# A change to a kernel

A Trainium2 kernel in raw Bass. Each change is traced through the code before it is run; then its result is given, and at the end why.

## The inputs

The reference program's inputs, by name, type and shape:

~~~text
x: float32 [128, 64, 128]
ctx_1024: float32 [128, 64, 128]
L0_xattn_Wk_w: float32 [128, 128]
L0_xattn_Wk_b: float32 [128]
L0_xattn_Wq_w: float32 [128, 128]
L0_xattn_Wq_b: float32 [128]
L0_xattn_Wv_w: float32 [128, 128]
L0_xattn_Wv_b: float32 [128]
L0_xattn_Wo_w: float32 [128, 128]
L0_xattn_Wo_b: float32 [128]
L0_ffn_qweights: int32 [6, 128, 128]
L0_ffn_scales: float32 [6, 128, 8]
L0_ffn_biases: float32 [6, 128]
L0_ffn_lora_a: float32 [6, 32, 128]
L0_ffn_lora_b: float32 [6, 128, 32]
L0_ffn_ln_gamma: float32 [3, 128]
L0_ffn_ln_beta: float32 [3, 128]
~~~

## The kernel

This version passes the check below. Parts that the changes do not touch are left out, as marked.

~~~python
from contextlib import ExitStack
import concourse.bass as bass
from concourse import mybir
F32 = mybir.dt.float32
F16 = mybir.dt.float16
BF16 = mybir.dt.bfloat16
I32 = mybir.dt.int32
ALU = mybir.AluOpType
ACT = mybir.ActivationFunctionType
AX_X = mybir.AxisListType.X
BATCH, SEQ, D = 128, 64, 128
HEADS = 16
DH = D // HEADS
TOKENS = BATCH * SEQ
P = 128
TILE = P
CHUNK = 512
TPC = CHUNK // TILE
NCHUNK = TOKENS // CHUNK
PPC = CHUNK // (2 * SEQ)
GROUPS = 4
SLOTS = HEADS // GROUPS
TERMS = 4
GROUP = 16
NSC = D // GROUP
RANK = 32
NLIN = 6
NBLK = 3
EPS = 1e-5
SCALE = 1.0 / (DH ** 0.5)
STACK_DMAS = TERMS * SLOTS + TERMS
ROW_BQ, ROW_BK, ROW_BV, ROW_BO = 0, 1, 2, 3
ROW_BL = 4
ROW_GAMMA = ROW_BL + NLIN
ROW_BETA = ROW_GAMMA + NBLK
NROWS = ROW_BETA + NBLK
BIAS_ROWS = [ROW_BV, ROW_BO, ROW_BL, ROW_BL + 2, ROW_BL + 4]
STAGES = 8
EARLY = {13: (0,), 14: (1, 2), 16: (3, 4)}
FIRST_STEP = 5
def build(nc, x, ctx_in, wk, bk, wq, bq, wv, bv, wo, bo, qw, qs, qb, la, lb, gamma, beta, out):
    x_t = x.rearrange("b s d -> (b s) d").rearrange("(c t p) d -> c p t d", t=TPC, p=P)
    ctx_t = ctx_in.rearrange("b s d -> (b s) d").rearrange("(c t p) d -> c p t d", t=TPC, p=P)
    out_t = out.rearrange("b s d -> (b s) d").rearrange("(c t p) d -> c p t d", t=TPC, p=P)
    x_pt = x.rearrange("b s d -> (b s) d").rearrange("(c t p) d -> p c t d", t=TPC, p=P)
    parts_dram = nc.dram_tensor("qk_parts", [NCHUNK, 2, 2, P, CHUNK], F16, kind="Internal").ap()
    with ExitStack() as es:
        def sb(name, shape, dt=F32):
            return es.enter_context(nc.sbuf_tensor(name, shape, dt))
        def ps(name, shape, dt=F32):
            return es.enter_context(nc.psum_tensor(name, shape, dt))
        def sem(name):
            return es.enter_context(nc.semaphore(name))
        ident = sb("ident", [P, P])
        ident_bf = sb("ident_bf", [P, P], BF16)
        neg_ident = sb("neg_ident", [P, P], F16)
        minus_half = sb("minus_half", [P, 2 * TPC])
        w_in = {k: sb("w_in_" + k, [P, P]) for k in "qkvo"}
        rows = sb("rows", [NROWS, P])
        rows_h = sb("rows_h", [NROWS, P])
# ... lines 61 to 64 left out
        w_t = {k: sb("w_t_" + k, [P, P]) for k in "qkv"}
        wo_split = sb("wo_split", [P, 2, 2, P])
        wo_t = sb("wo_t", [P, 2, 2, P])
        cols = sb("cols", [P, NROWS])
        cols_h = sb("cols_h", [P, NROWS])
        row_mid = sb("row_mid", [NROWS, P], BF16)
        row_r1 = sb("row_r1", [NROWS, P])
        row_r2 = sb("row_r2", [NROWS, P])
        bias3 = sb("bias3", [P, P], BF16)
        pick = sb("pick", [P, NROWS], BF16)
        pick_a = sb("pick_a", [P, NROWS])
        pick_row = sb("pick_row", [P, len(BIAS_ROWS), P], BF16)
# ... lines 77 to 80 left out
        x_all = sb("x_all", [P, NCHUNK, TPC, D])
        ctx_sb = [sb(f"ctx_sb{i}", [P, TPC, D]) for i in range(2)]
# ... lines 83 to 93 left out
        q_stack = [sb(f"q_stack{i}", [P, GROUPS, SLOTS, CHUNK], F16) for i in range(2)]
        v_diag = [sb(f"v_diag{i}", [P, PPC * HEADS * 32]) for i in range(2)]
# ... lines 96 to 113 left out
        work1 = ps("work1", [P, CHUNK])
        bank = [score_ps[0][:, 0:CHUNK], score_ps[0][:, CHUNK:], score_ps[1][:, 0:CHUNK], score_ps[1][:, CHUNK:],
                att_ps[:, :], wo_ps[:, :], work0[:, :], work1[:, :]]
        s_wload = sem("s_wload")
        s_fload = sem("s_fload")
        s_const = sem("s_const")
        s_cast = sem("s_cast")
        s_wperm = sem("s_wperm")
        s_split = sem("s_split")
        s_tr = sem("s_tr")
        s_wready = sem("s_wready")
        s_pick = sem("s_pick")
# ... lines 126 to 129 left out
        s_weff = sem("s_weff")
        s_lint_ps = sem("s_lint_ps")
        s_lint = sem("s_lint")
        s_xin = [sem(f"s_xin{i}") for i in range(3)]
        s_ctxin = [sem(f"s_ctxin{i}") for i in range(2)]
        s_aggr = sem("s_aggr")
        s_bn = sem("s_bn")
        s_stats = sem("s_stats")
        s_rstd = sem("s_rstd")
# ... lines 139 to 174 left out
        def live(c):
            return not isinstance(c, int) or 0 <= c < NCHUNK
        def some(count):
            return not isinstance(count, int) or count > 0
        def query0(pair, b):
            return 256 * (pair // 2) + SEQ * (pair % 2) + TILE * b
# ... lines 181 to 190 left out
        def steps(eng, body):
            for t in range(FIRST_STEP, 8):
                body(t, t % 2)
            with eng.Fori(4, 8) as i:
                body(2 * i, 0)
                body(2 * i + 1, 1)
            for t in range(16, NCHUNK + STAGES - 1):
                body(t, t % 2)
        def first_layer_bank(v, t):
            return bank[6] if isinstance(t, int) and t == 2 else bank[3 - v]
        def transpose_bank(v, t):
            return bank[3] if isinstance(t, int) and t < FIRST_STEP else (None, bank[5], bank[4], bank[3])[v]
        def second_layer_bank(v, t):
            return bank[6] if isinstance(t, int) and t < FIRST_STEP else (None, bank[4], bank[3], bank[6])[v]
        block = es.enter_context(nc.Block())
        @block.sync
        def _(sp):
            for k, src in (("q", wq), ("k", wk)):
                sp.dma_start(w_in[k][:, :], src).then_inc(s_wload, 16)
            for r, src in ((ROW_BQ, bq), (ROW_BK, bk), (ROW_BV, bv), (ROW_BO, bo)):
                sp.dma_start(rows[r:r + 1, :], src.rearrange("(a n) -> a n", a=1)).then_inc(s_wload, 16)
            sp.dma_start(rows[ROW_BL:ROW_BL + NLIN, :], qb).then_inc(s_wload, 16)
            sp.dma_start(rows[ROW_GAMMA:ROW_GAMMA + NBLK, :], gamma).then_inc(s_wload, 16)
            sp.dma_start(rows[ROW_BETA:ROW_BETA + NBLK, :], beta).then_inc(s_wload, 16)
            for k, src in (("v", wv), ("o", wo)):
                sp.dma_start(w_in[k][:, :], src).then_inc(s_wload, 16)
            def chunk(c, par, half):
                if isinstance(c, int) and c == -2:
                    sp.dma_start(x_all[:, 2:, :, :], x_pt[:, 2:, :, :]).then_inc(s_xin[2], 16)
                    sp.dma_start(qw_in[:, :, :], qw.rearrange("l o d -> o l d")).then_inc(s_fload, 16)
                    sp.dma_start(qs_in[:, :, :], qs.rearrange("l o s -> o l s")).then_inc(s_fload, 16)
                    la_rows = la.rearrange("l r d -> (l r) d")
                    sp.dma_start(la_in[0][:, :], la_rows[0:P, :]).then_inc(s_fload, 16)
                    sp.dma_start(la_in[1][:, :], la_rows[P:, :]).then_inc(s_fload, 16)
                    sp.dma_start(lb_in[:, :, :], lb.rearrange("l o r -> o l r")).then_inc(s_fload, 16)
                if live(c + 4):
                    if live(c + 2):
                        sp.wait_ge(s_ctx_ps, c + 3)
                    sp.dma_start(ctx_sb[par][:, :, :], ctx_t[c + 4]).then_inc(s_ctxin[par], 16)
                if live(c + 2):
                    sp.wait_ge(s_q_lo, c + 3)
                    sp.dma_start(parts_dram[c + 2, 0].rearrange("l f t -> f l t"),
                                 parts[par][:, 0, :, :]).then_inc(s_q_out, 16)
                    if live(c):
                        sp.wait_ge(s_scores, PPC * (c + 1))
                    sp.wait_ge(s_k_lo, c + 3)
                    sp.dma_start(parts_dram[c + 2, 1].rearrange("l f t -> f l t"),
                                 parts[par][:, 1, :, :]).then_inc(s_k_out, 16)
                    sp.wait_ge(s_q_out, 16 * (c + 3))
                    for t in range(TERMS):
                        src = parts_dram[c + 2, 0, t % 2].rearrange("(g s j) t -> s j g t", g=GROUPS, s=SLOTS)
                        for s in range(SLOTS):
                            r = 32 * t + DH * s
                            sp.dma_start(q_stack[par][r:r + DH, :, s, :], src[s]).then_inc(s_stack[par], 16)
                    sp.wait_ge(s_k_out, 16 * (c + 3))
                    for t in range(TERMS):
                        sp.dma_start(k_stack[par][32 * t:32 * t + 32, :, :],
                                     parts_dram[c + 2, 1, t // 2].rearrange("(g r) t -> r g t", g=GROUPS)
                                     ).then_inc(s_stack[par], 16)
            sp.dma_start(x_all[:, 0, :, :], x_t[0]).then_inc(s_xin[0], 16)
            sp.dma_start(ctx_sb[0][:, :, :], ctx_t[0]).then_inc(s_ctxin[0], 16)
            sp.dma_start(x_all[:, 1, :, :], x_t[1]).then_inc(s_xin[1], 16)
            def step(t, par):
                k = t - 7
                if live(k):
                    sp.wait_ge(p_out, k + 1)
                    sp.dma_start(out_t[k], x_all[:, k, :, :]).then_inc(s_store, 16)
            chunks(sp, chunk, step)
            steps(sp, step)
            sp.wait_ge(s_store, 16 * NCHUNK)
        @block.gpsimd
        def _(pool):
            nc.gpsimd.memset(ident[:, :], 0.0).then_inc(s_const, 1)
            pool.wait_ge(s_const, 1)
            nc.gpsimd.affine_select(out=ident[:, :], in_=ident[:, :], compare_op=ALU.not_equal, fill=1.0, base=0,
                                    pattern=[[-1, P]], channel_multiplier=1).then_inc(s_const, 1)
            nc.gpsimd.memset(minus_half[:, :], -0.5).then_inc(s_const, 1)
            nc.gpsimd.memset(bias3[:, :], 0.0).then_inc(s_const, 1)
            nc.gpsimd.memset(wo_split[:, :, :, :], 0.0).then_inc(s_const, 1)
            for i in range(2):
                nc.gpsimd.memset(q_stack[i][:, :, :, :].bitcast(F32), 0.0).then_inc(s_const, 1)
            for i in range(2):
                nc.gpsimd.memset(v_diag[i][:, :], 0.0).then_inc(s_const, 1)
            def chunk(c, par, half):
                for p in range(PPC):
                    n = PPC * c + p
                    mc = c - (p == 0)
                    if live(mc):
                        m = n - 1
                        pool.wait_ge(s_rz, m + 1)
                        e = probs[(p - 1) % 4]
                        nc.gpsimd.tensor_tensor(e[:, :, :], e[:, :, :],
                                                rz[(p - 1) % 4][:, :].unsqueeze(1).broadcast_to([P, HEADS, SEQ]),
                                                ALU.mult).then_inc(s_probs, 1)
                    if p == 1 and live(c + 3):
                        pool.wait_ge(s_stats, c + 4)
                        if some(c + 3):
                            pool.wait_ge(s_xln, c + 3)
                        nc.gpsimd.tensor_tensor(rstd[:, :], veps[:, :], minus_half[:, 0:TPC], ALU.pow).then_inc(s_rstd, 1)
                        pool.wait_ge(s_rstd, c + 4)
                        nc.gpsimd.tensor_tensor(nmr[:, :], negmean[:, :], rstd[:, :], ALU.mult).then_inc(s_nmr, 1)
            def norm_scales(b, lo, hi, count):
                pool.wait_ge(p_st[b], count)
                nc.gpsimd.tensor_tensor(rs2[b][:, lo:hi], ve2[b][:, lo:hi], minus_half[:, lo:hi],
                                        ALU.pow).then_inc(p_rs[b], 1)
                pool.wait_ge(p_rs[b], count)
                nc.gpsimd.tensor_tensor(nmr2[b][:, lo:hi], nm2[b][:, lo:hi], rs2[b][:, lo:hi],
                                        ALU.mult).then_inc(p_nmr[b], 1)
            def step(t, par):
                if live(t) or live(t - 6):
                    if live(t - 7):
                        pool.wait_ge(p_z[3], t - 6)
                    norm_scales(0, 0 if live(t) else TPC, 2 * TPC if live(t - 6) else TPC, t + 1)
                if live(t - 4) or live(t - 2):
                    if live(t - 5):
                        pool.wait_ge(p_z[2], t - 4)
                    if live(t - 3):
                        pool.wait_ge(p_z[1], t - 2)
                    norm_scales(1, 0 if live(t - 4) else TPC, 2 * TPC if live(t - 2) else TPC, t - 1)
                if live(t):
                    if some(t - 1):
                        pool.wait_ge(p_zt[0], t - 1)
                    nc.gpsimd.tensor_tensor(z[0][par][:, :, :], x_all[:, t, :, :],
                                            rs2[0][:, 0:TPC].unsqueeze(2).broadcast_to([P, TPC, D]),
                                            ALU.mult).then_inc(p_z0, 1)
                    pool.wait_ge(p_nmr[0], t + 1)
                    pool.wait_ge(p_z0, t + 1)
                    nc.gpsimd.tensor_tensor(z[0][par][:, :, :], z[0][par][:, :, :],
                                            nmr2[0][:, 0:TPC].unsqueeze(2).broadcast_to([P, TPC, D]),
                                            ALU.add).then_inc(p_z[0], 1)
            chunks(pool, chunk, step)
            steps(pool, step)
        @block.vector
        def _(dve):
            dve.wait_ge(s_const, 2)
            nc.vector.tensor_copy(ident_bf[:, :], ident[:, :]).then_inc(s_cast, 1)
            nc.vector.tensor_scalar(neg_ident[:, :], ident[:, :], -1.0, None, ALU.mult).then_inc(s_cast, 1)
            nc.vector.tensor_tensor(pick_a[:, :], ident[:, 0:NROWS], ident[:, 32:32 + NROWS], ALU.add).then_inc(s_pick, 1)
            dve.wait_ge(s_pick, 1)
            nc.vector.tensor_tensor(pick[:, :], pick_a[:, :], ident[:, 64:64 + NROWS], ALU.add).then_inc(s_pick, 1)
            dve.wait_ge(s_pick, 2)
            for i, r in enumerate(BIAS_ROWS):
                nc.vector.tensor_copy(pick_row[:, i, :], pick[:, r:r + 1].broadcast_to([P, P])).then_inc(s_pick, 1)
            dve.wait_ge(s_wload, 16 * 11)
            dve.wait_ge(s_const, 5)
            wo_cols = w_in["o"][:, :].rearrange("p (j o u) -> p o u j", o=2, u=8)
            for o in range(2):
                for b in range(2):
                    dst = wo_split[:, o, b, :].rearrange("p (u b j) -> p b u j", u=8, b=2)
                    nc.vector.tensor_copy(dst[:, b], wo_cols[:, o]).then_inc(s_wperm, 1)
            nc.vector.tensor_copy(rows_h[:, :].rearrange("p (h j) -> p h j", j=DH),
                                  rows[:, :].rearrange("p (j h) -> p h j", j=DH)).then_inc(s_wperm, 1)
            nc.vector.tensor_copy(bias3[0:NROWS, :], rows[:, :]).then_inc(s_split, 1)
            dve.wait_ge(s_split, 1)
            nc.vector.tensor_tensor(row_r1[:, :], rows[:, :], bias3[0:NROWS, :], ALU.subtract).then_inc(s_split, 1)
            dve.wait_ge(s_split, 2)
            nc.vector.tensor_copy(bias3[32:32 + NROWS, :], row_r1[:, :]).then_inc(s_split, 1)
            nc.vector.tensor_copy(row_mid[:, :], row_r1[:, :]).then_inc(s_split, 1)
            dve.wait_ge(s_split, 4)
            nc.vector.tensor_tensor(row_r2[:, :], row_r1[:, :], row_mid[:, :],
                                    ALU.subtract).then_inc(s_split, 1)
            dve.wait_ge(s_split, 5)
            nc.vector.tensor_copy(bias3[64:64 + NROWS, :], row_r2[:, :]).then_inc(s_split, 1)
            def feed_forward_weights():
                dve.wait_ge(s_fload, 16 * 5)
                nc.vector.tensor_scalar(w_deq[:, :, :], qw_in[:, :, :], 1.0 / 7.5, -1.0, ALU.mult,
                                        ALU.add).then_inc(s_deq, 1)
                dve.wait_ge(s_deq, 1)
                nc.vector.tensor_tensor(
                    w_deq[:, :, :].rearrange("p l (s e) -> p (l s) e", e=GROUP),
                    w_deq[:, :, :].rearrange("p l (s e) -> p (l s) e", e=GROUP),
                    qs_in[:, :, :].rearrange("p l s -> p (l s)").unsqueeze(2).broadcast_to([P, NLIN * NSC, GROUP]),
                    ALU.mult).then_inc(s_deq, 1)
                dve.wait_ge(s_lbt_ps, 2)
                nc.vector.tensor_copy(lb_t[0][:, :], bank[4][:, 0:P]).then_inc(s_lbt, 1)
                nc.vector.tensor_copy(lb_t[1][:, :], bank[5][0:2 * RANK, 0:P]).then_inc(s_lbt, 1)
                dve.wait_ge(s_deq, 2)
                for i in range(NLIN):
                    dve.wait_ge(s_lora, i + 1)
                    nc.vector.tensor_tensor(w_eff[:, i, :], bank[i % 4][:, 0:P] if i < 4 else bank[i][:, 0:P],
                                            w_deq[:, i, :], ALU.add).then_inc(s_weff, 1)
            def combine(k, bn_done, step_done, used, done, st, ag, ve, nm):
                dve.wait_ge(bn_done, k + 1)
                nc.vector.tensor_tensor(ag[:, 0, :], st[:, :, 1], st[:, :, 4], ALU.add)
                nc.vector.scalar_tensor_tensor(ag[:, 1, :], st[:, :, 2], EPS * D, st[:, :, 5], ALU.add, ALU.add)
                nc.vector.tensor_tensor(ag[:, 2, :], st[:, :, 1], st[:, :, 4], ALU.subtract).then_inc(step_done, 1)
                dve.wait_ge(step_done, 2 * k + 1)
                nc.vector.scalar_tensor_tensor(ag[:, 3, :], ag[:, 2, :], 0.25, ag[:, 2, :], ALU.mult,
# ... lines 379 to 383 left out
                nc.vector.scalar_tensor_tensor(ve[:, :], ag[:, 1, :], 1.0 / D, ag[:, 3, :], ALU.mult,
                                               ALU.add).then_inc(done, 1)
            def chunk(c, par, half):
                if isinstance(c, int) and c == -1:
                    feed_forward_weights()
                for p in range(PPC):
                    n = PPC * c + p
                    if live(c):
                        dve.wait_ge(s_scores, n + 1)
                        if some(n - 1):
                            dve.wait_ge(s_shifted, n - 1)
                        nc.vector.tensor_reduce(negmax[p % 2][:, :],
                                                score_ps[p % 2][:, :].rearrange("p (h k) -> p k h", k=SEQ),
                                                AX_X, ALU.max, negate=True).then_inc(s_negmax, 1)
                    if p == 1 and live(c + 3):
                        if isinstance(c, int) and c + 3 < 3:
                            dve.wait_ge(s_xin[c + 3], 16)
                        for t in range(TPC):
                            ins = nc.vector.bn_stats(stats[:, t, :], x_all[:, c + 3, t, :])
                        ins.then_inc(s_bn, 1)
                        combine(c + 3, s_bn, s_aggr, s_nmr, s_stats, stats, agg, veps, negmean)
                    mc = c - (p == 0)
                    if live(mc):
                        m = n - 1
                        q = (p - 1) % 2
                        dve.wait_ge(s_exp, m + 1)
                        nc.vector.tensor_reduce(zsum[q][:, :], probs[(p - 1) % 4][:, :, :].rearrange("p h k -> p k h"),
                                                AX_X, ALU.add).then_inc(s_zsum, 1)
                        dve.wait_ge(s_zsum, m + 1)
                        if some(m - 3):
                            dve.wait_ge(s_probs, m - 3)
                        nc.vector.reciprocal(rz[(p - 1) % 4][:, :], zsum[q][:, :]).then_inc(s_rz, 1)
                    if p == 3 and live(c - 2):
                        dve.wait_ge(s_wo, c - 1)
                        nc.vector.tensor_tensor(x_all[:, c - 2, :, :],
                                                wo_ps[:, :].rearrange("p (t d) -> p t d", t=TPC),
                                                x_all[:, c - 2, :, :], ALU.add).then_inc(s_x2, 1)
            def batch_stats(b, lo, hi, count):
                combine(count - 1, p_bn[b], p_mv[b], p_nmr[b], p_st[b], st2[b][:, lo:hi, :], ag2[b][:, :, lo:hi],
                        ve2[b][:, lo:hi], nm2[b][:, lo:hi])
            def step(t, par):
                if isinstance(t, int) and t <= FIRST_STEP:
                    dve.wait_ge(s_x2, t + 1 if t < FIRST_STEP else NCHUNK)
                if live(t):
                    for i in range(TPC):
                        ins = nc.vector.bn_stats(st2[0][:, i, :], x_all[:, t, i, :])
                if live(t - 6):
                    dve.wait_ge(p_y[3], t - 5)
                    for i in range(TPC):
                        ins = nc.vector.bn_stats(st2[0][:, TPC + i, :], bank[0][:, TILE * i:TILE * (i + 1)])
                if live(t) or live(t - 6):
                    ins.then_inc(p_bn[0], 1)
                    batch_stats(0, 0 if live(t) else TPC, 2 * TPC if live(t - 6) else TPC, t + 1)
                if live(t - 4):
                    dve.wait_ge(p_y[2], t - 3)
                    for i in range(TPC):
                        ins = nc.vector.bn_stats(st2[1][:, i, :], bank[1][:, TILE * i:TILE * (i + 1)])
                if live(t - 2):
                    dve.wait_ge(p_y[1], t - 1)
                    for i in range(TPC):
                        ins = nc.vector.bn_stats(st2[1][:, TPC + i, :], first_layer_bank(1, t)[:, TILE * i:TILE * (i + 1)])
                if live(t - 4) or live(t - 2):
                    ins.then_inc(p_bn[1], 1)
                    batch_stats(1, 0 if live(t - 4) else TPC, 2 * TPC if live(t - 2) else TPC, t - 1)
                for v, k in ((3, t - 7), (2, t - 5), (1, t - 3)):
                    if live(k):
                        q = (par - 2 * v - 1) % 2
                        dve.wait_ge(p_c[v], k + 1)
                        if v == 3:
                            if some(k):
                                dve.wait_ge(p_ht, k)
                        elif some(k - 1):
                            dve.wait_ge(p_h[v + 1], k - 1)
                        nc.vector.scalar_tensor_tensor(h[v][0 if v == 3 else q][:, :], second_layer_bank(v, t),
                                                       cols[:, ROW_BL + 2 * v - 1:ROW_BL + 2 * v],
                                                       h[v - 1][q][:, :], ALU.add, ALU.add).then_inc(p_h[v], 1)
                if live(t - 7):
                    k = t - 7
                    dve.wait_ge(p_ht, k + 1)
                    nc.vector.tensor_tensor(x_all[:, k, :, :], bank[5].rearrange("p (t d) -> p t d", t=TPC),
                                            x_all[:, k, :, :], ALU.add).then_inc(p_out, 1)
            chunks(dve, chunk, step)
            steps(dve, step)
        @block.scalar
        def _(act):
            for i, k in enumerate("qkv"):
                act.wait_ge(s_tr, i + 1)
                nc.scalar.activation(w_t[k][:, :].rearrange("p (h j) -> p h j", j=DH),
                                     bank[i][:, 0:P].rearrange("p (j h) -> p h j", j=DH), ACT.Copy).then_inc(s_wready, 1)
            act.wait_ge(s_tr, 4)
            nc.scalar.activation(cols[:, :], bank[3][:, 0:NROWS], ACT.Copy).then_inc(s_wready, 1)
            nc.scalar.activation(cols_h[:, :], bank[3][:, NROWS:2 * NROWS], ACT.Copy).then_inc(s_wready, 1)
            act.wait_ge(s_tr, 5)
            nc.scalar.activation(wo_t[:, :, :, :].rearrange("p o b n -> p (o b n)"), bank[4], ACT.Copy).then_inc(s_wready, 1)
            act.wait_ge(s_wready, 6)
            def feed_forward_weights():
                for i in range(NLIN):
                    act.wait_ge(s_lint_ps, i + 1)
                    nc.scalar.activation(lin_t[:, i, :], bank[i][:, 0:P] if i < 4 else bank[i % 4][:, P:2 * P],
                                         ACT.Copy).then_inc(s_lint, 1)
            def chunk(c, par, half):
                if isinstance(c, int) and c == -1:
                    feed_forward_weights()
                def exponentials(p):
                    n = PPC * c + p
                    act.wait_ge(s_shifted, n + 1)
                    if some(n - 3):
                        act.wait_ge(s_pv, n - 3)
                    nc.scalar.activation(probs[p][:, :, :].rearrange("p h k -> p (h k)"), score_ps[p % 2][:, :],
                                         ACT.Exp, scale=SCALE).then_inc(s_exp, 1)
                if live(c):
                    exponentials(0)
                if live(c + 2):
                    act.wait_ge(s_ctx_ps, c + 3)
                    if some(c + 1):
                        act.wait_ge(s_v_ps, c + 1)
                    nc.scalar.activation(ctx_tr[par][:, :], work1[:, :], ACT.Copy).then_inc(s_ctx_t, 1)
                    act.wait_ge(s_xln_ps, c + 3)
                    if some(c + 2):
                        act.wait_ge(s_q_ps, c + 2)
                    nc.scalar.activation(xln_t[:, :], work0[:, :], ACT.Copy).then_inc(s_xln_t, 1)
                if live(c):
                    exponentials(1)
                if live(c + 2):
                    act.wait_ge(s_q_ps, c + 3)
                    if some(c + 1):
                        act.wait_ge(s_q_out, 16 * (c + 1))
                    nc.scalar.activation(parts[par][:, 0, 0, :], work0[:, :], ACT.Identity,
                                         bias=cols_h[:, ROW_BQ:ROW_BQ + 1]).then_inc(s_q_hi, 1)
                    act.wait_ge(s_q_rest, c + 3)
                    nc.scalar.activation(parts[par][:, 0, 1, :], work0[:, :], ACT.Identity,
                                         bias=cols_h[:, ROW_BQ:ROW_BQ + 1]).then_inc(s_q_lo, 1)
                if live(c - 1):
                    act.wait_ge(s_pv, PPC * c)
                    if some(c - 2):
                        act.wait_ge(s_wo, c - 2)
                    nc.scalar.activation(att_t[1 - par][:, :, :].rearrange("p o t -> p (o t)"), att_ps[:, :],
                                         ACT.Copy).then_inc(s_att_t, 1)
                if live(c):
                    exponentials(2)
                if live(c + 2):
# ... lines 525 to 527 left out
                    nc.scalar.activation(parts[par][:, 1, 0, :], work1[:, :], ACT.Identity,
                                         bias=cols_h[:, ROW_BK:ROW_BK + 1]).then_inc(s_k_hi, 1)
                    act.wait_ge(s_k_rest, c + 3)
                    nc.scalar.activation(parts[par][:, 1, 1, :], work1[:, :], ACT.Identity,
                                         bias=cols_h[:, ROW_BK:ROW_BK + 1]).then_inc(s_k_lo, 1)
                if live(c):
                    exponentials(3)
                if live(c + 1):
                    act.wait_ge(s_v_ps, c + 2)
                    if live(c - 1):
                        act.wait_ge(s_pv, PPC * c)
                    elif isinstance(c, int) and c == -1:
                        act.wait_ge(s_const, 9)
                    for b in range(2):
                        dst = v_diag[1 - par][SEQ * b:SEQ * (b + 1), :].rearrange("p (u a e) -> p u a e", a=4, e=16)
# ... lines 543 to 562 left out
            def step(t, par):
                for v, k in ((3, t - 7), (2, t - 5), (1, t - 3)):
                    if live(k):
                        act.wait_ge(p_zt[v], k + 1)
                        if some(k):
                            act.wait_ge(p_c[v], k)
                        nc.scalar.activation(g[v - 1][:, :], transpose_bank(v, t), ACT.Gelu,
                                             bias=cols[:, ROW_BETA + v - 1:ROW_BETA + v],
                                             scale=cols[:, ROW_GAMMA + v - 1:ROW_GAMMA + v]).then_inc(p_g[v], 1)
                if live(t - 6):
                    normalise(3, t - 6, 0, TPC, t + 1, bank[0])
                if live(t - 4):
                    normalise(2, t - 4, 1, 0, t - 1, bank[1])
                if live(t - 2):
                    normalise(1, t - 2, 1, TPC, t - 1, first_layer_bank(1, t))
                if live(t - 1):
                    k = t - 1
                    act.wait_ge(p_zt[0], k + 1)
                    if some(k - 1):
                        act.wait_ge(p_h[1], k - 1)
                    nc.scalar.activation(h[0][(par - 1) % 2][:, :], bank[7], ACT.Copy).then_inc(p_h[0], 1)
            chunks(act, chunk, step)
            steps(act, step)
        @block.tensor
        def _(pe):
            pe.wait_ge(s_const, 2)
            pe.wait_ge(s_wload, 16 * 11)
            for i, k in enumerate("qkv"):
                nc.tensor.transpose(bank[i][:, 0:P], w_in[k][:, :], ident[:, :]).then_inc(s_tr, 1)
            pe.wait_ge(s_wperm, 5)
            nc.tensor.transpose(bank[3][:, 0:NROWS], rows[:, :], ident[0:NROWS, 0:NROWS])
            nc.tensor.transpose(bank[3][:, NROWS:2 * NROWS], rows_h[:, :],
                                ident[0:NROWS, 0:NROWS]).then_inc(s_tr, 1)
            for o in range(2):
                for b in range(2):
                    ins = nc.tensor.transpose(bank[4][:, P * (2 * o + b):P * (2 * o + b + 1)], wo_split[:, o, b, :],
                                              ident[:, :])
            ins.then_inc(s_tr, 1)
            pe.wait_ge(s_wready, 6)
            pe.wait_ge(s_cast, 2)
            pe.wait_ge(s_pick, 2 + len(BIAS_ROWS))
            pe.wait_ge(s_split, 6)
            def feed_forward_weights():
                pe.wait_ge(s_fload, 16 * 5)
                lb_cols = lb_in[:, :, :].rearrange("p l r -> p (l r)")
                nc.tensor.transpose(bank[4][:, 0:P], lb_cols[:, 0:P], ident[:, :]).then_inc(s_lbt_ps, 1)
                nc.tensor.transpose(bank[5][0:2 * RANK, 0:P], lb_cols[:, P:], ident[:, :]).then_inc(s_lbt_ps, 1)
                pe.wait_ge(s_lbt, 2)
                for i in range(NLIN):
                    r = RANK * (i % 4)
                    nc.tensor.matmul(bank[i][:, 0:P], lb_t[i // 4][r:r + RANK, :], la_in[i // 4][r:r + RANK, :],
                                     start=True, stop=True).then_inc(s_lora, 1)
                for i in range(NLIN):
                    pe.wait_ge(s_weff, i + 1 if i < 4 else NLIN)
                    if i >= 4:
                        pe.wait_ge(s_lint, i - 3)
                    nc.tensor.transpose(bank[i][:, 0:P] if i < 4 else bank[i % 4][:, P:2 * P], w_eff[:, i, :],
                                        ident[:, :]).then_inc(s_lint_ps, 1)
            def bias_rows(dst, which, head_major=False):
                src = bias3[:, :].rearrange("p (j h) -> p h j", j=DH) if head_major else bias3[:, :]
                src = src.unsqueeze(1).broadcast_to([P, TPC] + list(src.shape[1:]))
                nc.tensor.matmul(dst, pick_row[:, which, :], src, start=True, stop=False, skip_group_check=True)
            def project_out(t, att):
                b, u = t % 2, t // 2
                for o in range(2):
                    ins = nc.tensor.matmul(wo_ps[:, TILE * t:TILE * (t + 1)], att[:, o, TILE * u:TILE * (u + 1)],
                                           wo_t[:, o, b, :], start=False, stop=o == 1, skip_group_check=True)
                return ins
            def chunk(c, par, half):
                if isinstance(c, int) and c == -1:
                    feed_forward_weights()
                for p in range(PPC):
                    n = PPC * c + p
                    mc, mp = (c, p + 1) if p < 3 else (c + 1, 0)
                    if live(mc):
                        m = n + 1
                        mpar = mp % 2
                        mb = par if p < 3 else 1 - par
                        if mp == 0:
                            mh = half if par == 0 else half + 1
                            pe.wait_ge(s_stack[mb], 16 * STACK_DMAS * (mh + 1))
                            if isinstance(c, int) and c == -1:
                                pe.wait_ge(s_lint, NLIN)
                        if some(m - 1):
                            pe.wait_ge(s_exp, m - 1)
# ... lines 648 to 734 left out
            def transpose_z(v, k, dst, i=0):
                pe.wait_ge(p_z[v], k + 1)
                for t in range(TPC):
                    ins = nc.tensor.transpose(dst[:, TILE * t:TILE * (t + 1)], z[v][i][:, t, :], ident[:, :])
                ins.then_inc(p_zt[v], 1)
            def first_layer(v, hk, dst):
                bias_rows(dst, 1 + v)
                for t in range(TPC):
                    ins = nc.tensor.matmul(dst[:, TILE * t:TILE * (t + 1)], hk[:, TILE * t:TILE * (t + 1)],
                                           lin_t[:, 2 * v - 2, :], start=False, stop=True, skip_group_check=True)
                ins.then_inc(p_y[v], 1)
            def step(t, par):
                if isinstance(t, int):
                    if t == 1:
                        pe.wait_ge(s_k_lo, NCHUNK)
                    elif t == 2:
                        pe.wait_ge(s_v, NCHUNK)
                    elif t == 3:
                        pe.wait_ge(s_exp, PPC * NCHUNK)
                    elif t == FIRST_STEP:
                        pe.wait_ge(s_x2, NCHUNK)
                for v, k in ((3, t - 6), (2, t - 4), (1, t - 2)):
                    if live(k):
                        pe.wait_ge(p_h[v - 1], k + 1)
                        if some(k):
                            pe.wait_ge(p_z[v], k)
                        first_layer(v, h[v - 1][(par - 2 * v) % 2], first_layer_bank(v, t))
                if live(t - 7):
                    if live(t - 6):
                        pe.wait_ge(p_h[2], t - 5)
                    transpose_z(3, t - 7, transpose_bank(3, t))
                if live(t - 5):
                    if live(t - 4):
                        pe.wait_ge(p_h[1], t - 3)
                    transpose_z(2, t - 5, transpose_bank(2, t))
                if live(t - 3):
                    if live(t - 8):
                        pe.wait_ge(p_out, t - 7)
                    transpose_z(1, t - 3, transpose_bank(1, t))
                if live(t - 1):
                    if some(t - 1):
                        pe.wait_ge(p_h[0], t - 1)
                    transpose_z(0, t - 1, bank[7], 1 - par)
                for v, k in ((3, t - 7), (2, t - 5), (1, t - 3)):
                    if live(k):
                        pe.wait_ge(p_g[v], k + 1)
                        if some(k):
                            pe.wait_ge(p_h[v], k)
                        nc.tensor.matmul(second_layer_bank(v, t), lin_t[:, 2 * v - 1, :], g[v - 1][:, :], start=True,
                                         stop=True).then_inc(p_c[v], 1)
                if live(t - 7):
                    pe.wait_ge(p_h[3], t - 6)
                    if live(t - 8):
                        pe.wait_ge(p_out, t - 7)
                    for i in range(TPC):
                        ins = nc.tensor.transpose(bank[5][:, TILE * i:TILE * (i + 1)],
                                                  h[3][0][:, TILE * i:TILE * (i + 1)], ident[:, :])
                    ins.then_inc(p_ht, 1)
            chunks(pe, chunk, step)
            steps(pe, step)
_INS = ["x", "ctx_1024", "L0_xattn_Wk_w", "L0_xattn_Wk_b", "L0_xattn_Wq_w", "L0_xattn_Wq_b", "L0_xattn_Wv_w",
        "L0_xattn_Wv_b", "L0_xattn_Wo_w", "L0_xattn_Wo_b", "L0_ffn_qweights", "L0_ffn_scales", "L0_ffn_biases",
        "L0_ffn_lora_a", "L0_ffn_lora_b", "L0_ffn_ln_gamma", "L0_ffn_ln_beta"]
def kernel(**inputs):
# ... lines 799 to 804 left out
    for name in _INS:
        a = _np.ascontiguousarray(inputs[name])
        arrays[f"in_{name}"] = a
        args.append(nc.dram_tensor(f"in_{name}", a.shape, _mybir.dt.from_np(a.dtype), kind="ExternalInput").ap())
    args.append(nc.dram_tensor("out_0", (BATCH, SEQ, D), F32, kind="ExternalOutput").ap())
# ... lines 810 to 813 left out
~~~

## The check

Each version is built for the chip and then run in the instruction-level simulator with its race detector on. The run must end, and the outputs must be finite and agree with the reference within bounds. A version can fail by a data race, a semaphore race, a deadlock, NaN or inf, wrong values, a read of memory that it has not written, or a refusal by the build. The simulator fills memory that was never written with NaN and refuses most reads of bytes that still belong to an earlier tile. The race detector takes semaphore waits and drains, with what follows from them, as order. Queue order serves between TensorE's matmuls and transposes, except in the row-tile case below; on another engine it does not order a compute instruction's write after an earlier compute instruction's read, whatever the distance. It also counts as data races, when nothing orders them, two engines on one PSUM bank and 32-partition quadrant, reads included; two matmuls from different row tiles of one tiling mode into one bank and quadrant; and two Pool instructions in which different Q7 cores both read or both write the same 16 partitions, the cores being counted from each operand's start partition. A wait on an engine's compute instruction covers its earlier compute instructions. Most reads of SBUF or PSUM bytes last written under another tensor's name are refused, padding included.

## Change 1, to the kernel above

~~~diff
--- before.py
+++ after.py
@@ -114,7 +114,9 @@
         work1 = ps("work1", [P, CHUNK])
         bank = [score_ps[0][:, 0:CHUNK], score_ps[0][:, CHUNK:], score_ps[1][:, 0:CHUNK], score_ps[1][:, CHUNK:],
                 att_ps[:, :], wo_ps[:, :], work0[:, :], work1[:, :]]
-        s_wload = sem("s_wload")
+        s_qk_load = sem("s_qk_load")
+        s_row_load = sem("s_row_load")
+        s_vo_load = sem("s_vo_load")
         s_fload = sem("s_fload")
         s_const = sem("s_const")
         s_cast = sem("s_cast")
@@ -130,7 +132,7 @@
         s_weff = sem("s_weff")
         s_lint_ps = sem("s_lint_ps")
         s_lint = sem("s_lint")
-        s_xin = [sem(f"s_xin{i}") for i in range(3)]
+        s_xin = [sem(f"s_xin{i}") for i in range(4)]
         s_ctxin = [sem(f"s_ctxin{i}") for i in range(2)]
         s_aggr = sem("s_aggr")
         s_bn = sem("s_bn")
@@ -205,18 +207,21 @@
         block = es.enter_context(nc.Block())
         @block.sync
         def _(sp):
+            sp.dma_start(x_all[:, 0, :, :], x_t[0]).then_inc(s_xin[0], 16)
             for k, src in (("q", wq), ("k", wk)):
-                sp.dma_start(w_in[k][:, :], src).then_inc(s_wload, 16)
+                sp.dma_start(w_in[k][:, :], src).then_inc(s_qk_load, 16)
+            sp.dma_start(ctx_sb[0][:, :, :], ctx_t[0]).then_inc(s_ctxin[0], 16)
             for r, src in ((ROW_BQ, bq), (ROW_BK, bk), (ROW_BV, bv), (ROW_BO, bo)):
-                sp.dma_start(rows[r:r + 1, :], src.rearrange("(a n) -> a n", a=1)).then_inc(s_wload, 16)
-            sp.dma_start(rows[ROW_BL:ROW_BL + NLIN, :], qb).then_inc(s_wload, 16)
-            sp.dma_start(rows[ROW_GAMMA:ROW_GAMMA + NBLK, :], gamma).then_inc(s_wload, 16)
-            sp.dma_start(rows[ROW_BETA:ROW_BETA + NBLK, :], beta).then_inc(s_wload, 16)
+                sp.dma_start(rows[r:r + 1, :], src.rearrange("(a n) -> a n", a=1)).then_inc(s_row_load, 16)
+            sp.dma_start(rows[ROW_BL:ROW_BL + NLIN, :], qb).then_inc(s_row_load, 16)
+            sp.dma_start(rows[ROW_GAMMA:ROW_GAMMA + NBLK, :], gamma).then_inc(s_row_load, 16)
+            sp.dma_start(rows[ROW_BETA:ROW_BETA + NBLK, :], beta).then_inc(s_row_load, 16)
+            sp.dma_start(x_all[:, 1, :, :], x_t[1]).then_inc(s_xin[1], 16)
             for k, src in (("v", wv), ("o", wo)):
-                sp.dma_start(w_in[k][:, :], src).then_inc(s_wload, 16)
+                sp.dma_start(w_in[k][:, :], src).then_inc(s_vo_load, 16)
             def chunk(c, par, half):
                 if isinstance(c, int) and c == -2:
-                    sp.dma_start(x_all[:, 2:, :, :], x_pt[:, 2:, :, :]).then_inc(s_xin[2], 16)
+                    sp.dma_start(x_all[:, 2:4, :, :], x_pt[:, 2:4, :, :]).then_inc(s_xin[2], 16)
                     sp.dma_start(qw_in[:, :, :], qw.rearrange("l o d -> o l d")).then_inc(s_fload, 16)
                     sp.dma_start(qs_in[:, :, :], qs.rearrange("l o s -> o l s")).then_inc(s_fload, 16)
                     la_rows = la.rearrange("l r d -> (l r) d")
@@ -237,6 +242,8 @@
                     sp.dma_start(parts_dram[c + 2, 1].rearrange("l f t -> f l t"),
                                  parts[par][:, 1, :, :]).then_inc(s_k_out, 16)
                     sp.wait_ge(s_q_out, 16 * (c + 3))
+                    if isinstance(c, int) and c < 0:
+                        sp.wait_ge(s_const, c + 8)
                     for t in range(TERMS):
                         src = parts_dram[c + 2, 0, t % 2].rearrange("(g s j) t -> s j g t", g=GROUPS, s=SLOTS)
                         for s in range(SLOTS):
@@ -247,9 +254,8 @@
                         sp.dma_start(k_stack[par][32 * t:32 * t + 32, :, :],
                                      parts_dram[c + 2, 1, t // 2].rearrange("(g r) t -> r g t", g=GROUPS)
                                      ).then_inc(s_stack[par], 16)
-            sp.dma_start(x_all[:, 0, :, :], x_t[0]).then_inc(s_xin[0], 16)
-            sp.dma_start(ctx_sb[0][:, :, :], ctx_t[0]).then_inc(s_ctxin[0], 16)
-            sp.dma_start(x_all[:, 1, :, :], x_t[1]).then_inc(s_xin[1], 16)
+                if isinstance(c, int) and c == -1:
+                    sp.dma_start(x_all[:, 4:, :, :], x_pt[:, 4:, :, :]).then_inc(s_xin[3], 16)
             def step(t, par):
                 k = t - 7
                 if live(k):
@@ -265,13 +271,15 @@
             nc.gpsimd.affine_select(out=ident[:, :], in_=ident[:, :], compare_op=ALU.not_equal, fill=1.0, base=0,
                                     pattern=[[-1, P]], channel_multiplier=1).then_inc(s_const, 1)
             nc.gpsimd.memset(minus_half[:, :], -0.5).then_inc(s_const, 1)
-            nc.gpsimd.memset(bias3[:, :], 0.0).then_inc(s_const, 1)
-            nc.gpsimd.memset(wo_split[:, :, :, :], 0.0).then_inc(s_const, 1)
-            for i in range(2):
-                nc.gpsimd.memset(q_stack[i][:, :, :, :].bitcast(F32), 0.0).then_inc(s_const, 1)
-            for i in range(2):
-                nc.gpsimd.memset(v_diag[i][:, :], 0.0).then_inc(s_const, 1)
             def chunk(c, par, half):
+                if isinstance(c, int) and c == -2:
+                    nc.gpsimd.memset(bias3[:, :], 0.0).then_inc(s_const, 1)
+                    nc.gpsimd.memset(wo_split[:, :, :, :], 0.0).then_inc(s_const, 1)
+                    nc.gpsimd.memset(q_stack[0][:, :, :, :].bitcast(F32), 0.0).then_inc(s_const, 1)
+                if isinstance(c, int) and c == -1:
+                    nc.gpsimd.memset(q_stack[1][:, :, :, :].bitcast(F32), 0.0).then_inc(s_const, 1)
+                    for i in range(2):
+                        nc.gpsimd.memset(v_diag[i][:, :], 0.0).then_inc(s_const, 1)
                 for p in range(PPC):
                     n = PPC * c + p
                     mc = c - (p == 0)
@@ -325,32 +333,34 @@
             dve.wait_ge(s_const, 2)
             nc.vector.tensor_copy(ident_bf[:, :], ident[:, :]).then_inc(s_cast, 1)
             nc.vector.tensor_scalar(neg_ident[:, :], ident[:, :], -1.0, None, ALU.mult).then_inc(s_cast, 1)
-            nc.vector.tensor_tensor(pick_a[:, :], ident[:, 0:NROWS], ident[:, 32:32 + NROWS], ALU.add).then_inc(s_pick, 1)
-            dve.wait_ge(s_pick, 1)
-            nc.vector.tensor_tensor(pick[:, :], pick_a[:, :], ident[:, 64:64 + NROWS], ALU.add).then_inc(s_pick, 1)
-            dve.wait_ge(s_pick, 2)
-            for i, r in enumerate(BIAS_ROWS):
-                nc.vector.tensor_copy(pick_row[:, i, :], pick[:, r:r + 1].broadcast_to([P, P])).then_inc(s_pick, 1)
-            dve.wait_ge(s_wload, 16 * 11)
-            dve.wait_ge(s_const, 5)
-            wo_cols = w_in["o"][:, :].rearrange("p (j o u) -> p o u j", o=2, u=8)
-            for o in range(2):
-                for b in range(2):
-                    dst = wo_split[:, o, b, :].rearrange("p (u b j) -> p b u j", u=8, b=2)
-                    nc.vector.tensor_copy(dst[:, b], wo_cols[:, o]).then_inc(s_wperm, 1)
-            nc.vector.tensor_copy(rows_h[:, :].rearrange("p (h j) -> p h j", j=DH),
-                                  rows[:, :].rearrange("p (j h) -> p h j", j=DH)).then_inc(s_wperm, 1)
-            nc.vector.tensor_copy(bias3[0:NROWS, :], rows[:, :]).then_inc(s_split, 1)
-            dve.wait_ge(s_split, 1)
-            nc.vector.tensor_tensor(row_r1[:, :], rows[:, :], bias3[0:NROWS, :], ALU.subtract).then_inc(s_split, 1)
-            dve.wait_ge(s_split, 2)
-            nc.vector.tensor_copy(bias3[32:32 + NROWS, :], row_r1[:, :]).then_inc(s_split, 1)
-            nc.vector.tensor_copy(row_mid[:, :], row_r1[:, :]).then_inc(s_split, 1)
-            dve.wait_ge(s_split, 4)
-            nc.vector.tensor_tensor(row_r2[:, :], row_r1[:, :], row_mid[:, :],
-                                    ALU.subtract).then_inc(s_split, 1)
-            dve.wait_ge(s_split, 5)
-            nc.vector.tensor_copy(bias3[64:64 + NROWS, :], row_r2[:, :]).then_inc(s_split, 1)
+            def small_weights():
+                nc.vector.tensor_tensor(pick_a[:, :], ident[:, 0:NROWS], ident[:, 32:32 + NROWS], ALU.add).then_inc(s_pick, 1)
+                dve.wait_ge(s_pick, 1)
+                nc.vector.tensor_tensor(pick[:, :], pick_a[:, :], ident[:, 64:64 + NROWS], ALU.add).then_inc(s_pick, 1)
+                dve.wait_ge(s_pick, 2)
+                for i, r in enumerate(BIAS_ROWS):
+                    nc.vector.tensor_copy(pick_row[:, i, :], pick[:, r:r + 1].broadcast_to([P, P])).then_inc(s_pick, 1)
+                dve.wait_ge(s_row_load, 16 * 7)
+                nc.vector.tensor_copy(rows_h[:, :].rearrange("p (h j) -> p h j", j=DH),
+                                      rows[:, :].rearrange("p (j h) -> p h j", j=DH)).then_inc(s_wperm, 1)
+                dve.wait_ge(s_const, 5)
+                nc.vector.tensor_copy(bias3[0:NROWS, :], rows[:, :]).then_inc(s_split, 1)
+                dve.wait_ge(s_split, 1)
+                nc.vector.tensor_tensor(row_r1[:, :], rows[:, :], bias3[0:NROWS, :], ALU.subtract).then_inc(s_split, 1)
+                dve.wait_ge(s_split, 2)
+                nc.vector.tensor_copy(bias3[32:32 + NROWS, :], row_r1[:, :]).then_inc(s_split, 1)
+                nc.vector.tensor_copy(row_mid[:, :], row_r1[:, :]).then_inc(s_split, 1)
+                dve.wait_ge(s_split, 4)
+                nc.vector.tensor_tensor(row_r2[:, :], row_r1[:, :], row_mid[:, :],
+                                        ALU.subtract).then_inc(s_split, 1)
+                dve.wait_ge(s_split, 5)
+                nc.vector.tensor_copy(bias3[64:64 + NROWS, :], row_r2[:, :]).then_inc(s_split, 1)
+                dve.wait_ge(s_vo_load, 16 * 2)
+                wo_cols = w_in["o"][:, :].rearrange("p (j o u) -> p o u j", o=2, u=8)
+                for o in range(2):
+                    for b in range(2):
+                        dst = wo_split[:, o, b, :].rearrange("p (u b j) -> p b u j", u=8, b=2)
+                        nc.vector.tensor_copy(dst[:, b], wo_cols[:, o]).then_inc(s_wperm, 1)
             def feed_forward_weights():
                 dve.wait_ge(s_fload, 16 * 5)
                 nc.vector.tensor_scalar(w_deq[:, :, :], qw_in[:, :, :], 1.0 / 7.5, -1.0, ALU.mult,
@@ -384,10 +394,12 @@
                 nc.vector.scalar_tensor_tensor(ve[:, :], ag[:, 1, :], 1.0 / D, ag[:, 3, :], ALU.mult,
                                                ALU.add).then_inc(done, 1)
             def chunk(c, par, half):
-                if isinstance(c, int) and c == -1:
-                    feed_forward_weights()
+                if isinstance(c, int) and c == -2:
+                    small_weights()
                 for p in range(PPC):
                     n = PPC * c + p
+                    if isinstance(c, int) and c == -1 and p == 3:
+                        feed_forward_weights()
                     if live(c):
                         dve.wait_ge(s_scores, n + 1)
                         if some(n - 1):
@@ -398,6 +410,8 @@
                     if p == 1 and live(c + 3):
                         if isinstance(c, int) and c + 3 < 3:
                             dve.wait_ge(s_xin[c + 3], 16)
+                        if isinstance(c, int) and c + 3 == 4:
+                            dve.wait_ge(s_xin[3], 16)
                         for t in range(TPC):
                             ins = nc.vector.bn_stats(stats[:, t, :], x_all[:, c + 3, t, :])
                         ins.then_inc(s_bn, 1)
@@ -466,24 +480,27 @@
             steps(dve, step)
         @block.scalar
         def _(act):
-            for i, k in enumerate("qkv"):
-                act.wait_ge(s_tr, i + 1)
-                nc.scalar.activation(w_t[k][:, :].rearrange("p (h j) -> p h j", j=DH),
+            def transposed(i):
+                act.wait_ge(s_tr, (1, 2, 4)[i])
+                nc.scalar.activation(w_t["qkv"[i]][:, :].rearrange("p (h j) -> p h j", j=DH),
                                      bank[i][:, 0:P].rearrange("p (j h) -> p h j", j=DH), ACT.Copy).then_inc(s_wready, 1)
-            act.wait_ge(s_tr, 4)
-            nc.scalar.activation(cols[:, :], bank[3][:, 0:NROWS], ACT.Copy).then_inc(s_wready, 1)
-            nc.scalar.activation(cols_h[:, :], bank[3][:, NROWS:2 * NROWS], ACT.Copy).then_inc(s_wready, 1)
-            act.wait_ge(s_tr, 5)
-            nc.scalar.activation(wo_t[:, :, :, :].rearrange("p o b n -> p (o b n)"), bank[4], ACT.Copy).then_inc(s_wready, 1)
-            act.wait_ge(s_wready, 6)
+            transposed(0)
+            transposed(1)
             def feed_forward_weights():
                 for i in range(NLIN):
                     act.wait_ge(s_lint_ps, i + 1)
                     nc.scalar.activation(lin_t[:, i, :], bank[i][:, 0:P] if i < 4 else bank[i % 4][:, P:2 * P],
                                          ACT.Copy).then_inc(s_lint, 1)
             def chunk(c, par, half):
+                if isinstance(c, int) and c == -2:
+                    act.wait_ge(s_tr, 3)
+                    nc.scalar.activation(cols[:, :], bank[3][:, 0:NROWS], ACT.Copy).then_inc(s_wready, 1)
+                    nc.scalar.activation(cols_h[:, :], bank[3][:, NROWS:2 * NROWS], ACT.Copy).then_inc(s_wready, 1)
                 if isinstance(c, int) and c == -1:
-                    feed_forward_weights()
+                    transposed(2)
+                    act.wait_ge(s_tr, 5)
+                    nc.scalar.activation(wo_t[:, :, :, :].rearrange("p o b n -> p (o b n)"), bank[4],
+                                         ACT.Copy).then_inc(s_wready, 1)
                 def exponentials(p):
                     n = PPC * c + p
                     act.wait_ge(s_shifted, n + 1)
@@ -508,6 +525,8 @@
                     act.wait_ge(s_q_ps, c + 3)
                     if some(c + 1):
                         act.wait_ge(s_q_out, 16 * (c + 1))
+                    if isinstance(c, int) and c == -2:
+                        act.wait_ge(s_wready, 4)
                     nc.scalar.activation(parts[par][:, 0, 0, :], work0[:, :], ACT.Identity,
                                          bias=cols_h[:, ROW_BQ:ROW_BQ + 1]).then_inc(s_q_hi, 1)
                     act.wait_ge(s_q_rest, c + 3)
@@ -530,6 +549,8 @@
                     act.wait_ge(s_k_rest, c + 3)
                     nc.scalar.activation(parts[par][:, 1, 1, :], work1[:, :], ACT.Identity,
                                          bias=cols_h[:, ROW_BK:ROW_BK + 1]).then_inc(s_k_lo, 1)
+                if isinstance(c, int) and c == -1:
+                    feed_forward_weights()
                 if live(c):
                     exponentials(3)
                 if live(c + 1):
@@ -586,24 +607,29 @@
         @block.tensor
         def _(pe):
             pe.wait_ge(s_const, 2)
-            pe.wait_ge(s_wload, 16 * 11)
-            for i, k in enumerate("qkv"):
+            pe.wait_ge(s_qk_load, 16 * 2)
+            for i, k in enumerate("qk"):
                 nc.tensor.transpose(bank[i][:, 0:P], w_in[k][:, :], ident[:, :]).then_inc(s_tr, 1)
-            pe.wait_ge(s_wperm, 5)
+            pe.wait_ge(s_wperm, 1)
             nc.tensor.transpose(bank[3][:, 0:NROWS], rows[:, :], ident[0:NROWS, 0:NROWS])
             nc.tensor.transpose(bank[3][:, NROWS:2 * NROWS], rows_h[:, :],
                                 ident[0:NROWS, 0:NROWS]).then_inc(s_tr, 1)
-            for o in range(2):
-                for b in range(2):
-                    ins = nc.tensor.transpose(bank[4][:, P * (2 * o + b):P * (2 * o + b + 1)], wo_split[:, o, b, :],
-                                              ident[:, :])
-            ins.then_inc(s_tr, 1)
-            pe.wait_ge(s_wready, 6)
+            pe.wait_ge(s_wready, 2)
             pe.wait_ge(s_cast, 2)
-            pe.wait_ge(s_pick, 2 + len(BIAS_ROWS))
-            pe.wait_ge(s_split, 6)
+            def value_and_output_weights():
+                pe.wait_ge(s_vo_load, 16 * 2)
+                nc.tensor.transpose(bank[2][:, 0:P], w_in["v"][:, :], ident[:, :]).then_inc(s_tr, 1)
+                pe.wait_ge(s_wperm, 5)
+                for o in range(2):
+                    for b in range(2):
+                        ins = nc.tensor.transpose(bank[4][:, P * (2 * o + b):P * (2 * o + b + 1)],
+                                                  wo_split[:, o, b, :], ident[:, :])
+                ins.then_inc(s_tr, 1)
             def feed_forward_weights():
                 pe.wait_ge(s_fload, 16 * 5)
+                pe.wait_ge(s_wready, 6)
+                pe.wait_ge(s_pick, 2 + len(BIAS_ROWS))
+                pe.wait_ge(s_split, 6)
                 lb_cols = lb_in[:, :, :].rearrange("p l r -> p (l r)")
                 nc.tensor.transpose(bank[4][:, 0:P], lb_cols[:, 0:P], ident[:, :]).then_inc(s_lbt_ps, 1)
                 nc.tensor.transpose(bank[5][0:2 * RANK, 0:P], lb_cols[:, P:], ident[:, :]).then_inc(s_lbt_ps, 1)
@@ -630,9 +656,11 @@
                 return ins
             def chunk(c, par, half):
                 if isinstance(c, int) and c == -1:
-                    feed_forward_weights()
+                    value_and_output_weights()
                 for p in range(PPC):
                     n = PPC * c + p
+                    if isinstance(c, int) and c == -1 and p == 3:
+                        feed_forward_weights()
                     mc, mp = (c, p + 1) if p < 3 else (c + 1, 0)
                     if live(mc):
                         m = n + 1
~~~

### Trace

1. Hunks in order.
   - `s_wload` becomes `s_qk_load` (2 DMAs), `s_row_load` (7) and `s_vo_load` (2). `s_xin` grows to 4.
   - SP: the loads of x 0, ctx 0 and x 1 move among the weights. x 2:4 goes on `s_xin[2]`, x 4: on `s_xin[3]` at c = -1. A new `s_const` wait of c + 8 precedes the `q_stack` DMAs.
   - Pool: only ident and `minus_half` stay in the preamble. The memsets of `bias3`, `wo_split` and `q_stack[0]` go to c = -2; those of `q_stack[1]` and `v_diag` go to c = -1.
   - DVE: the picks, splits and `wo_split` copies become `small_weights` at c = -2. `feed_forward_weights` moves to c = -1, p == 3. A wait on `s_xin[3]` is added at c + 3 == 4.
   - ACT: w_t q and k are copied first, cols at c = -2, v and wo at c = -1. A `s_wready` 4 wait is added; feed-forward moves later.
   - PE: q, k and rows are transposed first, v and wo at c = -1, feed-forward at p == 3. Waits move along.

2. Load counts. The q/k DMAs are 2, giving 32, and PE waits `16 * 2`. The row DMAs are 4 + 3 = 7, giving 112, and DVE waits `16 * 7`. The v/o DMAs give 32, and both DVE and PE wait 32. Every wait asks for the complete total, so partial DMA increments cannot satisfy one early. PE reads `rows` after `s_wperm` 1, whose DVE producer follows the `s_row_load` wait. This closes.

3. Are chunks of x read before they land? DVE waits `s_xin[0..2]` at c = -3, -2, -1. Chunk 3 is in the 2:4 DMA, covered by `s_xin[2]`. Chunk 4 is read at c = 1. Is that c an int? The body of `chunks` is left out, but `p == 3 and live(c - 2)` counts any symbolic c as live, and at c = 1 it would index chunk -1 and wait for nothing. A symbolic loop therefore starts at 2 or later, and the new wait is emitted at c = 1. Later reads follow it in DVE's stream.

4. `s_const` counts: ident 1, affine_select 2, `minus_half` 3, `bias3` 4, `wo_split` 5, `q_stack[0]` 6, `q_stack[1]` 7, `v_diag` 8 and 9. SP at c = -2 waits 6 and writes `q_stack[0]`; at c = -1 it waits 7 and writes `q_stack[1]`. ACT waits 9 before filling `v_diag`. DVE waits 5 before `bias3` and `wo_split`. All match.

5. Which order went away with the removed block? DVE used to run `dve.wait_ge(s_const, 5)` in its preamble, before any `bn_stats`. Now its preamble waits only `s_const` 2; the wait for 5 sits in `small_weights` at c = -2. Who else relied on it?
   Pool's first norm does, at c = -3, p == 1, `live(0)`: `pool.wait_ge(s_stats, 1)`, then `tensor_tensor(rstd, veps, minus_half[:, 0:TPC], ALU.pow)`. `minus_half` is Pool's own memset (`s_const` 3), and Pool never waits for 3 itself.

6. Before the change the path was: memset `minus_half` (3), through `s_const` 5, DVE wait, DVE stats, `s_stats` 1, Pool wait, pow. Now DVE's chunk -3 is: `s_const` 2 (ident only), two casts, `s_xin[0]`, `bn_stats`, `combine`, `s_stats` 1. Could the unprinted lines of `combine` wait for 3? Its arguments carry `s_bn`, `s_aggr`, `s_nmr` and `s_stats`; it has no `s_const` argument and also serves the later step phase, where it is passed other semaphores. For chunk 0 no increment of these follows `s_const` 3: `s_nmr` comes after the pow itself. No printed wait supplies the edge.

7. Does Pool's own queue order it? With the other memsets moved to c = -2 and c = -1, the pow is the next Pool engine instruction after the `minus_half` memset; only a sequencer wait lies between. The Trainium skill's GPSIMD page says completion gates whatever waits on the semaphore and does not hold back the next Pool instruction. Its warned-of stale read concerns a different core's partitions; here both instructions start at partition 0, so each core reads its own. That lessens the silicon danger, but the check takes semaphores and drains as order and grants queue order to TensorE. This kernel itself separates same-partition Pool pairs with waits: `pool.wait_ge(s_rstd, c + 4)` between rstd's write and its read, and `pool.wait_ge(s_const, 1)` after the ident memset. The memset and pow thus form an unordered write and read of `minus_half`, on every schedule.

8. Is it closed for the columns or later trips? The pow reads columns 0:TPC, inside the memset's 2·TPC. From c = -2, DVE's wait for 5 precedes `s_stats` 2, so only the first trip is bare.

9. Deadlock at the start? PE waits `s_wperm` 1 from DVE at c = -2. DVE needs `s_const` 5 from Pool at c = -2, and Pool needs `s_stats` 1 from DVE at c = -3, which needs only x chunk 0. No cycle appears.

10. `s_tr` and `s_wready`. Transposes count q 1, k 2, rows 3, v 4, wo 5; ACT waits (1, 2, 4), 3 and 5. ACT increments: q and k 2, cols 3, cols_h 4, v 5, wo 6. PE waits 2, then 6 inside feed-forward; ACT waits 4 before using `cols_h`. These agree.

11. Feed-forward at c = -1: PE and DVE enter at p == 3, ACT after `s_k_lo` for chunk 1. If PE's K projection lay after p == 3's start, ACT would block. Those PE lines are left out, so this is not claimed. The v transposes use banks 2 and 4, read by ACT before `s_wready` 6, on which feed-forward waits.

12. Weighing: load counts, x chunks and startup waits hold. The `minus_half` read in Pool's first pow has lost the only order it had, through DVE's early wait for `s_const` 5. It occurs in the first chunk trip and is independent of timing. The value would probably still be right, so a report of unordered access is the expected first failure. The remaining doubt is whether the detector accepts same-core Pool order for a read after a write.

Verdict before the run: it fails with a data race (chance of passing: 24 in 100).

### Result

The version failed with a data race.

~~~text
RaceCondition: Single-core race (core 0)
READ(minus_half) without proper synchronization with prior op WRITE(minus_half) which is Pool instruction #8, but this READ is only synchronized with Pool instructions through #7.
Prior Instruction I-480 :  PL Memset out=[dt.float32@minus_half_set:[[8, 128], [1, 8]]] mode=Const constant=3204448256  update:S[s_const]++1
Current Instruction I-482 :  PL TensorTensor wait:S[s_stats]>=1 out=[dt.float32@rstd_set:[[4, 128], [1, 4]]] in=[dt.float32@veps_set:[[4, 128], [1, 4]], dt.float32@minus_half_set:[[8, 128], [1, 4]]] op=AluOpType.pow  update:S[s_rstd]++1
  F
~~~

## Trying a fix

Steps 5 to 7 found it: the WRITE, Memset I-480, is Pool instruction #8; the READ, pow I-482, waits only for `s_stats` 1 and is ordered through #7. A Pool wait for `s_const` 3 right after that memset covers every `minus_half` reader, `norm_scales` included.

~~~diff
--- before.py
+++ after.py
@@ -272,4 +272,5 @@
                                     pattern=[[-1, P]], channel_multiplier=1).then_inc(s_const, 1)
             nc.gpsimd.memset(minus_half[:, :], -0.5).then_inc(s_const, 1)
+            pool.wait_ge(s_const, 3)
             def chunk(c, par, half):
                 if isinstance(c, int) and c == -2:
~~~

Ident's memset, `affine_select` and the `minus_half` memset bring `s_const` to exactly 3, all ahead of the wait, so it cannot block and orders the memset before every pow. Later counts 4 to 9 stay as they are. The remaining risk is a second fault behind the first, chiefly in the moved feed-forward part, where PE and ACT meet around left-out lines at c = -1. The printed counts agree, so a pass is likelier. Chance of passing: 80 in 100.

The patched version passed the check.

The run confirms the missing edge: one Pool wait for `s_const` 3 is enough, and no second fault showed in the check. The patch cures the fault, since the memset has completed before Pool goes on. It gives up only Pool's freedom to run ahead of that memset and takes back no part of the change. The forecast's doubt about feed-forward rested on left-out lines. The patched version was not run on a chip.

## Why change 1 failed

The rule comes from the check and the message: order is taken from semaphore waits and drains, and Pool's queue order does not serve for this read after a write. Before the change, DVE's preamble wait for `s_const` 5 stood ahead of any `bn_stats`, so the first `s_stats` already implied the finished memset.

Harm on a chip is unclear: the Trainium skill's GPSIMD page measures stale reads where a different Q7 core wrote the partitions, and here each core reads its own.

The trace in hindsight. The forecast was right. Steps 5 and 6 decided it, and both hold. The run bears out that the left-out lines of `combine` supply no edge, and it settles the doubt of step 12: same-core Pool order did not serve here.

Step 11 has a false phrase, "The v transposes use banks 2 and 4": v fills `bank[2]` only, and `bank[4]` takes the four `wo_split` transposes. Its conclusion about `s_wready` 6 stands. Step 9's "needs only x chunk 0" leaves out DVE's preamble wait for `s_const` 2, which step 6 lists; Pool's preamble supplies it, so the finding of no cycle stands. Steps 3 and 11 met left-out lines: step 3 argued from the `live` tests, and step 11 made no claim. The patched version's pass shows no failure from either under the check.

To carry over. When a start-up wait is moved later or off one engine, list the other engines that drew order from it indirectly, including the producer of the constant itself. A Pool instruction that reads what an earlier Pool instruction wrote needs a semaphore or drain path to that write for this check, even on the same partitions.
